# Warm-up matmuls on the tensor engine among the first projection jobs

A Trainium2 kernel in raw Bass, reviewed for correctness before it was run.

## The reference

~~~python
import numpy as np
import jax
import jax.numpy as jnp
def _softmax(x, axis=-1):
    return jax.nn.softmax(x, axis=axis)
def _gelu(x):
    return jax.nn.gelu(x, approximate=True)
def _silu(x):
    return jax.nn.silu(x)
def _sigmoid(x):
    return jax.nn.sigmoid(x)
def _layernorm(x, axis=-1, eps=1e-05):
    m = jnp.mean(x, axis=axis, keepdims=True)
    v = jnp.var(x, axis=axis, keepdims=True)
    return (x - m) / jnp.sqrt(v + eps)
def _scatter_add(tgt, idx, src, axis=0):
    return tgt.at[idx].add(src)
def _segment_sum(src, seg, n):
    return jax.ops.segment_sum(src, seg, n)
kernel_name = 'mk_seq_postln_d1_jaxref_r4_0ffbc5'
def setup_inputs(seed: int=0):
    np.random.seed(seed)
    _w = jnp.asarray
    def _L0_attn_setup():
        import math
        import jax, jax.numpy as jnp
        import numpy as np
        NUM_HEAD = 16
        EMB = 512
        HEAD_DIM = EMB // NUM_HEAD
        B, T = (2, 512)
        def get_slopes(n):
            start = 2 ** (-2 ** (-(math.log2(n) - 3)))
            return np.array([start * start ** i for i in range(n)], dtype=np.float32)
        key = jax.random.key(seed)
        ks = jax.random.split(key, 5)
        x = jax.random.normal(ks[0], (B, T, EMB), jnp.float32)
        def w(k, scale=0.02):
            return jax.random.normal(k, (EMB, EMB), jnp.float32) * scale
        return {'x': x, 'Wq': w(ks[1]), 'bq': jnp.zeros((EMB,), jnp.float32), 'Wk': w(ks[2]), 'bk': jnp.zeros((EMB,), jnp.float32), 'Wv': w(ks[3]), 'bv': jnp.zeros((EMB,), jnp.float32), 'Wo': w(ks[4], scale=0.02 / math.sqrt(24)), 'bo': jnp.zeros((EMB,), jnp.float32)}
    _L0_attn_in = _L0_attn_setup()
    def _L0_ffn_setup():
        import jax, jax.numpy as jnp
        import numpy as np
        D_MODEL = 512
        D_FF = 2048
        N_EXPERTS = 4
        B, S = (2, 512)
        key = jax.random.key(seed)
        ks = jax.random.split(key, 6)
        scale = 0.02
        return {'hidden_states': jax.random.normal(ks[0], (B, S, D_MODEL), dtype=jnp.float32), 'Wr': jax.random.normal(ks[1], (D_MODEL, N_EXPERTS), dtype=jnp.float32) * scale, 'br': jnp.zeros((N_EXPERTS,), dtype=jnp.float32), 'Wg': jax.random.normal(ks[2], (N_EXPERTS, D_MODEL, D_FF), dtype=jnp.float32) * scale, 'Wu': jax.random.normal(ks[3], (N_EXPERTS, D_MODEL, D_FF), dtype=jnp.float32) * scale, 'Wd': jax.random.normal(ks[4], (N_EXPERTS, D_FF, D_MODEL), dtype=jnp.float32) * scale}
    _L0_ffn_in = _L0_ffn_setup()
    _d = {'L0_attn_x': _L0_attn_in['x'], 'L0_attn_Wq': _L0_attn_in['Wq'], 'L0_attn_bq': _L0_attn_in['bq'], 'L0_attn_Wk': _L0_attn_in['Wk'], 'L0_attn_bk': _L0_attn_in['bk'], 'L0_attn_Wv': _L0_attn_in['Wv'], 'L0_attn_bv': _L0_attn_in['bv'], 'L0_attn_Wo': _L0_attn_in['Wo'], 'L0_attn_bo': _L0_attn_in['bo'], 'L0_ffn_Wr': _L0_ffn_in['Wr'], 'L0_ffn_br': _L0_ffn_in['br'], 'L0_ffn_Wg': _L0_ffn_in['Wg'], 'L0_ffn_Wu': _L0_ffn_in['Wu'], 'L0_ffn_Wd': _L0_ffn_in['Wd']}
    _x0 = _d['L0_attn_x']
    _d['L0_attn_x'] = jax.random.normal(jax.random.fold_in(jax.random.key(seed), 1), (4, 512, 512), dtype=_x0.dtype)
    del _x0
    return _d
def reference(L0_attn_x, L0_attn_Wq, L0_attn_bq, L0_attn_Wk, L0_attn_bk, L0_attn_Wv, L0_attn_bv, L0_attn_Wo, L0_attn_bo, L0_ffn_Wr, L0_ffn_br, L0_ffn_Wg, L0_ffn_Wu, L0_ffn_Wd):
    def _L0_attn_ref(x, Wq, bq, Wk, bk, Wv, bv, Wo, bo):
        import math
        import jax, jax.numpy as jnp
        import numpy as np
        NUM_HEAD = 16
        EMB = 512
        HEAD_DIM = EMB // NUM_HEAD
        B, T = (2, 512)
        def get_slopes(n):
            start = 2 ** (-2 ** (-(math.log2(n) - 3)))
            return np.array([start * start ** i for i in range(n)], dtype=np.float32)
        Bx, Tx, C = x.shape
        slopes = jnp.asarray(get_slopes(NUM_HEAD))
        def split_heads(y):
            return y.reshape(Bx, Tx, NUM_HEAD, HEAD_DIM).transpose(0, 2, 1, 3)
        q = split_heads(x @ Wq + bq)
        k = split_heads(x @ Wk + bk)
        v = split_heads(x @ Wv + bv)
        attn = jnp.einsum('bhqd,bhkd->bhqk', q, k) / jnp.sqrt(jnp.float32(HEAD_DIM))
        alibi = -slopes[:, None, None] * (Tx - 1 - jnp.arange(Tx, dtype=jnp.float32))[None, None, :]
        attn = attn + alibi
        causal = jnp.tril(jnp.ones((Tx, Tx), dtype=bool))[None, None]
        attn = jnp.where(causal, attn, jnp.finfo(jnp.float32).min)
        p = jax.nn.softmax(attn, axis=-1)
        out = jnp.einsum('bhqk,bhkd->bhqd', p, v).transpose(0, 2, 1, 3).reshape(Bx, Tx, C)
        return out @ Wo + bo
    def _L0_ffn_ref(hidden_states, Wr, br, Wg, Wu, Wd):
        import jax, jax.numpy as jnp
        import numpy as np
        D_MODEL = 512
        D_FF = 2048
        N_EXPERTS = 4
        B, S = (2, 512)
        b, s, d = hidden_states.shape
        x = hidden_states.reshape(-1, d)
        logits = x @ Wr + br
        probs = jax.nn.softmax(logits, axis=-1)
        top_w, top_idx = jax.lax.top_k(probs, 1)
        g = jnp.einsum('td,edf->tef', x, Wg)
        u = jnp.einsum('td,edf->tef', x, Wu)
        h = jax.nn.silu(g) * u
        y = jnp.einsum('tef,efd->ted', h, Wd)
        sel = jnp.take_along_axis(y, top_idx[:, :, None], axis=1)[:, 0]
        out = sel * top_w
        return out.reshape(b, s, d)
    x = L0_attn_x
    x = _layernorm(x + _L0_attn_ref(x, L0_attn_Wq, L0_attn_bq, L0_attn_Wk, L0_attn_bk, L0_attn_Wv, L0_attn_bv, L0_attn_Wo, L0_attn_bo), axis=-1)
    x = _layernorm(x + _L0_ffn_ref(x, L0_ffn_Wr, L0_ffn_br, L0_ffn_Wg, L0_ffn_Wu, L0_ffn_Wd), axis=-1)
    return x
_drawn_inputs = setup_inputs
def setup_inputs(seed=0):
    import zlib
    import numpy as np
    out = dict(_drawn_inputs(seed))
    spreads = {'L0_attn_bq': (0.0, 0.8),
     'L0_attn_bk': (0.0, 0.8),
     'L0_attn_bv': (0.0, 0.8),
     'L0_attn_bo': (0.0, 0.1),
     'L0_ffn_br': (0.0, 0.394)}
    factors = {'L0_attn_Wq': 8.0, 'L0_attn_Wk': 8.0, 'L0_attn_Wv': 4.601, 'L0_attn_Wo': 3.733}
    for name, (base, spread) in spreads.items():
        noise = np.random.default_rng([zlib.crc32(name.encode()), seed]).standard_normal(out[name].shape)
        drawn = base * np.exp(spread * noise) if base else spread * noise
        out[name] = jnp.asarray(drawn.astype(out[name].dtype))
    for name, factor in factors.items():
        out[name] = (out[name] * factor).astype(out[name].dtype)
    return out
~~~

## The kernel before

This version passed the check below.

Parts that the change does not touch are left out, as marked.

~~~python
import math
from collections import deque
from contextlib import ExitStack
import numpy as np
import concourse.bass as bass
from concourse import mybir
F32 = mybir.dt.float32
F32R = mybir.dt.float32r
I32 = mybir.dt.int32
U32 = mybir.dt.uint32
ALU = mybir.AluOpType
ACT = mybir.ActivationFunctionType
AX_X = mybir.AxisListType.X
P = 128
NB, SEQ, D = 4, 512, 512
NH = 16
HD = D // NH
GH = P // HD
KT = D // P
QT = SEQ // P
NG = NB * (NH // GH)
GPB = NH // GH
NT = NB * QT
NE, FF = 4, 2048
NS = NT + NE - 1
SW = NS + NS % 2
NC = FF // P
TRASH = 4096
VW = 2 * HD + 1
EPS = 1e-5
MASKED = -1e30
C_FULL, C_SLOT, C_TOKEN = 0, NT, NT + NS
C_QSCALE = C_TOKEN + NT
C_FIRST = C_QSCALE + KT
C_LANE = C_FIRST + SW + 1
N_SMALL = C_LANE + P
WK, WQ, WV, WO = range(4)
LOW, HIGH = {WQ: 0, WK: 3}, {WQ: 1, WK: 2}
LOW_PARTS = tuple(LOW.values())
STACKED = ((HIGH[WQ], HIGH[WK]), (LOW[WQ], HIGH[WK]), (HIGH[WQ], LOW[WK]))
FIRST = {WK: P, WQ: P, WV: 2 * P, WO: D}
QUERY_TILES = ((3,), (0, 1), (2,))
KEY_TILES = ((2,), (0,), (1, 3))
PER_HEAD = len(QUERY_TILES)
U = NB * NH * PER_HEAD
PER_GROUP = GH * PER_HEAD
T0 = NT - QT
LAST = NB - 1
DONE = (GPB - 1) * GH
AHEAD = 6
NUPS, NDS, NX = 2, 4, 3
LAG, VL = 7, 10
STEPS, WORK = U + VL, U + LAG
ROW_AT = LAG - PER_HEAD
NP, NSTK, NMAX = 4, 6, 3
CENTRE = 192
UP_STEPS = (14, 18)
DOWN_WITH = {2: (0,), 3: (1,), 4: (2,), 5: (3,), 6: (4,), 7: (5,), 8: (6,), 9: (7,)}
DOWN_AFTER = (8, 9)
PAIRS = [tuple(s for s in (s0, s0 + 1) if s < NS) for s0 in range(0, NS, 2)]
NPAIR = len(PAIRS)
U_BANKS, T_BANKS, D_BANKS = (0, 1, 7), (2, 3), (4, 5, 6)
SPLIT_BY = {0: "K", 1: "Q", 3: "V", 9: "bv_wo"}
EQ, DIFF, EXPD, MAX, POS, TILES, TMP, W, FULL, PAST = range(10)
R_DIFF, R_HOT, R_COUNT, R_PLACE, R_LANE = 3, 6, 11, 27, 28
R_ROWS = R_LANE + QT + 1
R_SLOT = R_ROWS + 3
R_OUT = R_SLOT + 4
def columns(n, part):
    return slice(FIRST[n], D) if part else slice(0, FIRST[n])
def part_of(n, m):
# ... lines 72 to 87 left out
def cost_of(job):
    kind, t = job[0], job[1]
    return {"xT": [53] * 4, "K": [213] * 12, "Q": [213] * 12, "V": [107] * 24, "bv_wo": [213] * 12,
            "OT": [53] * (3 if t // QT == LAST else 4), "OP": [213] * (9 if t // QT == LAST else 12),
            "x1t": [53] * 4, "logit": [107] * 8, "OT_last": [53] * 4, "OP_rest": [213] * 3}[kind]
# ... lines 93 to 114 left out
KQ_STEP, KQ_DUE = 2, 9
SHARE = ((370,) * GPB, (440, 580, 590, 450), (440, 580, 590, 450), (400, 440, 470, 500), (700,))
X_LOAD = 3
def make_plan():
    plan = Plan()
    first = [("xT", 0, k) for k in range(KT)] + [("K", 0), ("Q", 0), ("V", 0, 0), ("V", 0, 1)]
    for n, job in enumerate(first):
        plan.add(job, 2, n if job[0] == "xT" else None)
        plan.flushed[job] = 0
    ready = {("begun", "OP", -1), ("begun", "logit", -1)} | {("x", b, j) for b in range(2) for j in range(QT)} | {("read",) + job for job in first}
    queue, left, now_job, pending, later, over = deque(), [], None, [], deque(), 0
    fresh = []
    def needs(job):
        kind, t = job[0], job[1]
        if kind == "xT":
            return [("x", t, job[2])]
        if kind in ("K", "Q", "V"):
            group = t * 2 if kind == "V" else t
            return [("read", "xT", group // GPB, k) for k in range(KT)] + [("split", kind)]
        if kind == "OT":
            return [("o", t // QT * NH + (DONE if t // QT == LAST else NH) - 1), ("begun", "OP", t - 1)]
# ... lines 136 to 175 left out
    def rank(u, half, job):
# ... lines 177 to 180 left out
        if job[0] == "V" and g % GPB:
            return (3, 1, 3)[g % GPB - 1]
        return {"xT": 0, "OT": 0, "x1t": 1, "logit": 1 if g // GPB == LAST else 4}.get(job[0], 2)
    def kq_owed(g, u):
        later_kq = 2 * 12 * 213 if u - g * PER_GROUP < KQ_STEP and 0 < g < NG - 1 else 0
# ... lines 186 to 193 left out
    for u in range(STEPS):
# ... lines 195 to 207 left out
        if u < WORK:
# ... lines 209 to 224 left out
            for j in range(QT):
                if next_x and ("x", next_x, j) in ready and ("xT", next_x, j) not in turned:
                    turned.append(("xT", next_x, j))
                    queue.appendleft(turned[-1])
            if m == 0 and g and step == VL:
                queue.append(("V", g // 2 + 1, 0))
            if step == KQ_STEP and 0 < g < NG - 1:
                if g == 1:
                    queue.extend([("K", 2), ("Q", 2), ("V", 1, 0)])
                else:
                    first = [j for j in queue if j[0] == "xT" or m == 0 and j[0] == "V"]
                    for j in first:
                        queue.remove(j)
# ... lines 238 to 266 left out
def build(nc, x, Wq, bq, Wk, bk, Wv, bv, Wo, bo, Wr, br, Wg, Wu, Wd,
          c_ident, c_dist, c_before, c_small, c_qscale, out):
    SLOPE = slopes()
    plan = make_plan()
    x1_dram = nc.dram_tensor("x1_scratch", (NT * P, D), F32, kind="Internal").ap()
    x_rows = x.rearrange("b (t p) d -> b p t d", p=P)
    out_rows = out.rearrange("b t d -> (b t) d")
    with ExitStack() as ctx:
        ctx.enter_context(nc.allow_non_contiguous_dma(reason="small vectors laid across partitions"))
        def semaphore(name):
            return ctx.enter_context(nc.semaphore(name))
        banks = [ctx.enter_context(nc.psum_tensor(f"bank{i}", [P, 512], F32)) for i in range(8)]
# ... lines 279 to 319 left out
        p1 = Map(keep.at)
        w_hi = [p1.put(f"w_hi{n}", [P, KT, D], F32R) for n in range(3)]
        w_lo = [p1.put(f"w_lo{n}", [P, KT, D], F32R) for n in range(3)]
        after_kqv = p1.at
        w_hi.append(p1.put("w_hi3", [P, KT, D], F32R))
        w_lo.append(p1.put("w_lo3", [P, KT, D], F32R))
        dist = p1.put("dist", [P, SEQ], F32)
# ... lines 327 to 330 left out
        tile_counts = late.put("tile_counts", [P, 2, NT // 2 + NT, NE], F32)
        xT_hi = p1.put("xT_hi", [P, KT, SEQ], F32R)
        xT_lo = p1.put("xT_lo", [P, KT, SEQ], F32R)
        qk = p1.put("qk", [P, 4, SEQ], F32R)
# ... lines 335 to 382 left out
        s_x = [[semaphore(f"x_loaded{i}{j}") for j in range(QT)] for i in range(2)]
        s_qscale = semaphore("qscale_loaded")
        s_ident = semaphore("identity_loaded")
        s_const, s_const2 = semaphore("constants_loaded"), semaphore("late_constants_loaded")
        s_w = {(n, part): semaphore(f"w_loaded{n}{part}") for n in range(4) for part in range(1 if n == WO else 2)}
        s_x1 = [semaphore(f"x1_written{n}") for n in range(NX)]
        s_set = semaphore("constants_set")
        s_bq, s_wq = semaphore("bq_scaled"), semaphore("wq_scaled")
        s_wr_hi, s_wr = semaphore("wr_hi_done"), semaphore("wr_split")
        s_counting = semaphore("counting_matrices_set")
        s_whi, s_wlo, s_wlo1 = semaphore("w_hi_done"), semaphore("w_lo_done"), semaphore("w_lo_by_pool")
        s_wo_hi, s_wo = semaphore("wo_hi_done"), semaphore("wo_split")
        s_bv_hi, s_bv = semaphore("bv_hi_done"), semaphore("bv_split")
        s_xbo = semaphore("bias_added_to_x")
        s_stack = [semaphore(f"stacks_loaded{n}") for n in range(NSTK)]
        s_scores, s_biased = semaphore("scores_done"), semaphore("biased_done")
        s_maxT, s_maxrow = semaphore("maxima_turned"), semaphore("maxima_copied")
        s_rowin = [semaphore(f"maxima_stacked{n}") for n in range(2)]
        s_sT, s_exp, s_masked = semaphore("turned_scores_done"), semaphore("exp_done"), semaphore("masked")
        s_pThi, s_pTlo = semaphore("pT_hi_done"), semaphore("pT_lo_done")
        s_summed = semaphore("causal_summed")
        s_keyset, s_onesrow = semaphore("key_bias_set"), semaphore("row_of_ones_set")
        s_pv, s_pvhi, s_pvsum = semaphore("pv_done"), semaphore("pv_hi_copied"), semaphore("pv_summed")
        s_o, s_pvT, s_back = semaphore("o_done"), semaphore("pvT_copied"), semaphore("values_transposed")
        s_inv, s_vones = semaphore("row_inverse_done"), semaphore("ones_column_set")
        s_side, s_side_act, s_side_dve = semaphore("side_done"), semaphore("side_hi_taken"), semaphore("side_taken")
        s_logit0 = semaphore("logit_half_added")
        s_st, s_mv, s_ln = semaphore("stats_done"), semaphore("moments_done"), semaphore("row_normalised")
        s_var, s_rstd = semaphore("variance_guarded"), semaphore("rstd_done")
        s_lmean, s_lsq = semaphore("last_rows_mean"), semaphore("last_rows_squares")
        s_route = semaphore("routing_step")
        s_expd = semaphore("gate_exp_done")
        s_counts, s_rank, s_listed = semaphore("counts_done"), semaphore("ranks_done"), semaphore("slots_listed")
        s_placed = semaphore("weights_placed")
        s_upraw = [semaphore(f"up_raw_loaded{n}") for n in range(NUPS)]
        s_downraw = [semaphore(f"down_raw_loaded{n}") for n in range(NDS)]
        s_zeros = semaphore("tile_counts_padded")
        s_before = semaphore("earlier_tiles_counted")
        s_rows = [semaphore(f"rows_gathered{n}") for n in range(NS)]
        s_uphi, s_uplo, s_uplo_dve = semaphore("up_hi"), semaphore("up_lo_by_pool"), semaphore("up_lo_by_dve")
        s_dhi, s_dlo = semaphore("down_hi"), semaphore("down_lo")
        s_xsT, s_xsThi, s_xsTlo = semaphore("xsT"), semaphore("xsT_hi_done"), semaphore("xsT_lo_done")
        s_up, s_silu, s_h = semaphore("up_products"), semaphore("silu_done"), semaphore("h_done")
        s_hT, s_hThi, s_hTlo = semaphore("hT_done"), semaphore("hT_hi_done"), semaphore("hT_lo_done")
        s_down, s_y = semaphore("down_products"), semaphore("y_added")
        s_fst, s_fmv, s_fsq = semaphore("final_stats"), semaphore("final_moments"), semaphore("final_squares")
        s_fmean, s_fshift = semaphore("final_mean"), semaphore("final_shift")
        s_even, s_odd = semaphore("even_rows_done"), semaphore("odd_rows_done")
        s_fvar, s_frstd = semaphore("final_variance"), semaphore("final_rstd")
        s_out = semaphore("out_written")
        def done(*job):
            return plan.number[job]
        W_ORDER = [(WK, 0), (WQ, 0), (WV, 0), (WK, 1), (WQ, 1), (WV, 1)]
        w_count = {w: n + 1 for n, w in enumerate(W_ORDER)}
        xT_count = {b: max(done("xT", b, k) for k in range(KT)) for b in range(NB)}
        kqv_done = max(done("K", NG - 1), done("Q", NG - 1), done("V", NG // 2 - 1, 1))
        def stack_count(hd):
# ... lines 440 to 464 left out
        def sync(sp):
            def load_weight(n, part):
                cols = columns(n, part)
                w = {WK: Wk, WQ: Wq, WV: Wv, WO: Wo}[n]
                sp.dma_start(w_raw[:, n, :, cols],
                             w.rearrange("(k p) n -> p k n", p=P)[:, :, cols]).then_inc(s_w[n, part], 16)
            def load_x(b, j):
                sp.dma_start(x_tok[:, (b + 1) % 2, j, :], x_rows[b, :, j, :]).then_inc(s_x[b % 2][j], 16)
            def load_first_part(h, n, low):
                rows = slice(h * HD, (h + 1) * HD)
                for r, (q_part, k_part) in enumerate(STACKED):
                    part = k_part if n == WK else q_part
                    if (part in LOW_PARTS) == low:
                        sp.dma_start(stack[r * HD:(r + 1) * HD, h, 1 if n == WK else 0, :].bitcast(F32),
                                     qk[rows, part, :].bitcast(F32)).then_inc(s_stack[h], 16)
            def load_first_stack(h, n, job):
                sp.wait_ge(s_side_act, plan.act_number[job])
                load_first_part(h, n, False)
                sp.wait_ge(s_side_dve, plan.number[job])
                load_first_part(h, n, True)
            def load_stacks(hd):
                g, h = divmod(hd, GH)
# ... lines 487 to 522 left out
            for n, vec in enumerate((bk, bq, bv)):
                sp.dma_start(bias_col[:, n, :], vec.rearrange("(m p) -> p m", p=P)).then_inc(s_const, 16)
            load_weight(WK, 1)
            load_weight(WQ, 1)
            sp.dma_start(dist[:, :], c_dist).then_inc(s_const2, 16)
# ... lines 528 to 532 left out
            for h in (0, 1):
                load_first_stack(h, WK, ("K", 0))
            for h in (0, 1):
                load_first_stack(h, WQ, ("Q", 0))
# ... lines 537 to 575 left out
        def tensor(pe):
# ... lines 577 to 582 left out
            def side(job, i0, i1):
# ... lines 584 to 588 left out
                if i0 == 0 and prior is None and plan.number[job] > KT:
                    if plan.bank[job] < 4:
                        pe.wait_ge(s_biased, U)
                    else:
                        pe.wait_ge(s_exp, U)
                        pe.wait_ge(s_maxrow, NB * NH)
                if kind == "xT":
                    j = job[2]
                    if t == 0:
# ... lines 598 to 602 left out
                elif kind in ("K", "Q"):
                    n, m = {"K": WK, "Q": WQ}[kind], t % GPB
                    cols = slice(m * P, (m + 1) * P)
                    if i0 == 0:
                        pe.wait_ge(s_whi, w_count[n, part_of(n, m)])
                        if part_of(n, m) == 0:
                            pe.wait_ge(s_wlo, n + 1)
                        else:
                            pe.wait_ge(s_wlo1, n + 1)
                        pe.wait_ge(s_side_dve, xT_count[t // GPB])
                    mm = products(bank[:, :], lambda k: w_hi[n][:, k, cols], lambda k: w_lo[n][:, k, cols],
                                  lambda k: xT_hi[:, k, :], lambda k: xT_lo[:, k, :], range(KT), i0, i1)
                elif kind == "V":
                    half = job[2]
                    heads = slice(t * 2 * P % D, t * 2 * P % D + 2 * P)
                    if i0 == 0:
                        if heads.stop <= FIRST[WV]:
                            pe.wait_ge(s_whi, w_count[WV, 0])
                            pe.wait_ge(s_wlo, WV + 1)
                        else:
                            pe.wait_ge(s_whi, w_count[WV, 1])
                            pe.wait_ge(s_wlo1, WV + 1)
                        pe.wait_ge(s_side_dve, xT_count[t * 2 // GPB])
                    for n in range(2):
                        j = slice((2 * half + n) * P, (2 * half + n + 1) * P)
                        a, b = max(i0 - 12 * n, 0), min(i1 - 12 * n, 12)
                        if a < b:
                            mm = products(bank[:, n * 2 * P:(n + 1) * 2 * P],
                                          lambda k: xT_hi[:, k, j], lambda k: xT_lo[:, k, j],
                                          lambda k: w_hi[WV][:, k, heads], lambda k: w_lo[WV][:, k, heads], range(KT), a, b)
                elif kind == "bv_wo":
                    if i0 == 0:
                        pe.wait_ge(s_bv, 1)
                        pe.wait_ge(s_wo, 1)
                    mm = products(bank[:, :], lambda k: oT_hi[:, k, :], lambda k: oT_lo[:, k, :],
                                  lambda k: w_hi[WO][:, k, :], lambda k: w_lo[WO][:, k, :], range(KT), i0, i1)
                elif kind == "OT":
                    b, i = divmod(t, QT)
                    if i0 == 0:
                        pe.wait_ge(s_o, o_heads(t))
                    for k in range(i0, i1):
                        mm = pe.transpose(bank[:, k * P:(k + 1) * P], o_tok[:, b % 2, i, k * P:(k + 1) * P], ident[:, :])
                elif kind == "OT_last":
                    pe.wait_ge(s_o, NB * NH)
                    for i in range(QT):
                        mm = pe.transpose(bank[:, i * P:(i + 1) * P], o_tok[:, LAST % 2, i, (KT - 1) * P:], ident[:, :])
                elif kind == "OP":
                    if i0 == 0:
                        pe.wait_ge(s_side_dve, done("OT", t))
                        pe.wait_ge(s_wo, 1)
                    mm = products(bank[:, :], lambda k: oT_hi[:, k, :], lambda k: oT_lo[:, k, :],
                                  lambda k: w_hi[WO][:, k, :], lambda k: w_lo[WO][:, k, :],
                                  range(KT if t < T0 else KT - 1), i0, i1)
                elif kind == "OP_rest":
                    pe.wait_ge(s_side_dve, done("OT_last", 0))
                    mm = products(bank[:, :], lambda k: oT_hi[:, t % QT, :], lambda k: oT_lo[:, t % QT, :],
                                  lambda k: w_hi[WO][:, k, :], lambda k: w_lo[WO][:, k, :], [KT - 1], i0, i1)
                elif kind == "x1t":
                    if i0 == 0:
                        pe.wait_ge(s_ln, t + 1)
                    for k in range(i0, i1):
                        mm = pe.transpose(bank[:, k * P:(k + 1) * P], x1_row(t)[:, k * P:(k + 1) * P], ident[:, :])
                else:
                    w2 = wr_split[:, :, :, :].rearrange("p k s e -> p k (s e)")
                    if i0 == 0:
                        pe.wait_ge(s_side_dve, done("x1t", t))
                        pe.wait_ge(s_wr, 1)
                    for q in range(i0, i1):
                        k, st = q // 2, (x1T_hi, x1T_lo)[q % 2][x1T_at(t)]
                        mm = pe.matmul(bank[:, 0:2 * NE], st[:, k, :], w2[:, k, :], start=(q == 0), stop=(q == 2 * KT - 1))
                if i1 == len(cost_of(job)):
                    mm.then_inc(s_side, 1)
            def unit_scores(u):
                hd, n = divmod(u, PER_HEAD)
                slot, bank = hd % NSTK, banks[u % 2]
                if n == 0:
                    pe.wait_ge(s_stack[slot], stack_count(hd))
                if u >= 2:
                    pe.wait_ge(s_biased, u - 1)
                for i, at, width in spans(QUERY_TILES[n]):
                    mm = pe.matmul(bank[:, at:at + width], q_stack[0:3 * HD, slot, i * P:(i + 1) * P],
                                   k_stack[0:3 * HD, slot, 0:width], start=True, stop=True)
                mm.then_inc(s_scores, 1)
            def unit_turned(u):
                hd, n = divmod(u, PER_HEAD)
                slot, bank = hd % NSTK, banks[2 + u % 2]
                if n == 0:
                    pe.wait_ge(s_rowin[hd % 2], 16 * (hd // 2 + 1))
                if u == 0:
                    pe.wait_ge(s_onesrow, 1)
                if u >= 2:
                    pe.wait_ge(s_exp, u - 1)
                for j, at, width in key_spans(KEY_TILES[n]):
                    mm = pe.matmul(bank[:, at:at + width], k_stack[:, slot, j * P:(j + 1) * P], q_stack[:, slot, j * P:SEQ],
                                   start=True, stop=True)
                mm.then_inc(s_sT, 1)
            def row_of_maxima(hd):
                pe.wait_ge(s_biased, (hd + 1) * PER_HEAD)
                pe.transpose(banks[2 + (hd + 1) % 2][0:QT, 2 * P:3 * P], neg_max[:, hd % NMAX, :], ident[:, :]).then_inc(s_maxT, 1)
            def unit_values(u):
                hd, n = divmod(u, PER_HEAD)
                g, h = divmod(hd, GH)
                bank = banks[4 + hd % 2]
                pe.wait_ge(s_pTlo, u + 1)
                if u % (2 * PER_GROUP) == 0:
                    pe.wait_ge(s_side_dve, max(done("V", g // 2, 0), done("V", g // 2, 1)))
                if u == 0:
                    pe.wait_ge(s_vones, 2 * QT)
                if n == 0 and hd >= 2:
                    pe.wait_ge(s_pvsum, hd - 1)
                opens, closes = KEY_TILES[0][0], KEY_TILES[-1][-1]
                for j, at, _ in key_spans(KEY_TILES[n]):
                    for part in (pT_hi, pT_lo):
                        for c0, c1 in ((0, opens * P), (opens * P, SEQ)) if j == 0 and part is pT_hi else ((j * P, SEQ),):
                            mm = pe.matmul(bank[0:VW, c0:c1], v[:, g // 2 % 2, j, g % 2 * GH + h, :],
                                           part[:, u % NP, at + c0 - j * P:at + c1 - j * P],
                                           start=(j == opens and part is pT_hi), stop=(j == closes and part is pT_lo))
                mm.then_inc(s_pv, 1)
            def head_values(hd):
                bank = banks[4 + hd % 2]
                pe.wait_ge(s_pvT, hd + 1)
                for i in range(QT):
                    mm = pe.transpose(bank[:, i * VW:(i + 1) * VW], pvT[:, i * P:(i + 1) * P], ident[0:VW, 0:VW])
                mm.then_inc(s_back, 1)
            for job in list(plan.number)[0:KT + 4]:
                side(job, 0, len(cost_of(job)))
            for u in range(STEPS):
                if u < U:
                    unit_scores(u)
                if LAG <= u < U + LAG:
                    unit_turned(u - LAG)
                if is_head_step(u, ROW_AT):
                    row_of_maxima((u - ROW_AT) // PER_HEAD)
                if u < WORK:
                    for job, i0, i1 in plan.slices[u, 0]:
                        side(job, i0, i1)
                if u >= VL:
                    unit_values(u - VL)
                if u < WORK:
                    for job, i0, i1 in plan.slices[u, 1]:
                        side(job, i0, i1)
                if is_head_step(u, VL + PER_HEAD):
                    head_values((u - VL - PER_HEAD) // PER_HEAD)
            head_values(NB * NH - 1)
            def stay_awake(n):
                for _ in range(n):
                    pe.matmul(banks[4][:, :], up_w[0][0][:, 0, 0:P], up_w[0][0][:, 0:2, :].rearrange("p a f -> p (a f)"),
                              start=True, stop=True)
            pe.wait_ge(s_uphi, 2 * KT)
            pe.wait_ge(s_pvsum, NB * NH - 1)
            for job in plan.after_loop + plan.tail:
                side(job, 0, len(cost_of(job)))
                stay_awake({("OT", NT - 1): 6, ("OT_last", 0): 5, ("OP_rest", NT - 1): 7, ("x1t", T0 + 1): 9}.get(job, 0))
            pe.wait_ge(s_route, R_HOT)
            pe.wait_ge(s_counting, 1)
            hot = hot_pad[:, NT - 1:, :].rearrange("p t e -> p (t e)")
            pe.matmul(banks[1][:, 0:NT * NE], ones_r[:, :], hot, start=True, stop=True).then_inc(s_counts, 1)
            pe.matmul(banks[0][:, 0:NT * NE], before_r[:, :], hot, start=True, stop=True).then_inc(s_rank, 1)
            stay_awake(18)
            pe.wait_ge(s_placed, 2)
            for t in range(NT):
                if t % NB == 0:
                    pe.wait_ge(s_route, R_LANE + t // NB + 1)
                mm = pe.matmul(banks[2][:, 0:3 * SW], lane_hot[:, t, :], placed[:, t, :, :].rearrange("p k s -> p (k s)"),
                               start=(t == 0), stop=(t == NT - 1))
            mm.then_inc(s_listed, 1)
            stay_awake(28)
            registers = {}
            def split_rows(s):
                bank = banks[4 + s % 3]
                pe.wait_ge(s_rows[s], 16)
                if s >= 3:
                    pe.wait_ge(s_xsTlo, s - 2)
                for k in range(KT):
                    mm = pe.transpose(bank[:, k * P:(k + 1) * P], y[:, s, k * P:(k + 1) * P], ident[:, :])
                mm.then_inc(s_xsT, 1)
            def up_pair(c, pr):
                idx = c * NPAIR + pr
                bank = banks[U_BANKS[idx % 3]]
                if c == 0:
                    for s in (PAIRS[pr] if pr == 0 else ()) + (PAIRS[pr + 1] if pr + 1 < NPAIR else ()):
                        split_rows(s)
                if idx >= 3:
                    pe.wait_ge(s_h, idx - 2)
                if pr == 0:
                    pe.wait_ge(s_uphi, (c + 1) * NE * KT)
                    pe.wait_ge(s_uplo, up_pool_count(c, NE - 1))
                    if c:
                        pe.wait_ge(s_uplo_dve, c)
                for n, s in enumerate(PAIRS[pr]):
                    if c == 0:
                        pe.wait_ge(s_xsTlo, s + 1)
                        if s == 0:
                            pe.wait_ge(s_route, R_SLOT)
                        registers[s] = pe.alloc_register(f"slot{s}_expert")
                        pe.load(registers[s], slot_expert[0:1, s:s + 1])
                    at = pe.snap(registers[s], min_val=0, max_val=(NE - 1) * 2 * P) * 1
                    seq = [(a, w, k) for k in range(KT) for a, w in ((xsT_hi, 0), (xsT_lo, 0), (xsT_hi, 1))]
                    for q, (a, w, k) in enumerate(seq):
                        mm = pe.matmul(bank[:, n * 2 * P:(n + 1) * 2 * P], a[:, s, k, :],
                                       up_w[w][k][:, :, :].rearrange("p a f -> p (a f)")[:, bass.ds(at, 2 * P)],
                                       start=(q == 0), stop=(q == len(seq) - 1))
                mm.then_inc(s_up, 1)
            def transpose_pair(c, pr):
                idx = c * NPAIR + pr
                bank = banks[T_BANKS[idx % 2]]
                pe.wait_ge(s_h, idx + 1)
                if idx >= 2:
                    pe.wait_ge(s_hTlo, idx - 1)
                for n in range(len(PAIRS[pr])):
                    mm = pe.transpose(bank[:, n * P:(n + 1) * P], h_tok[:, idx % 2, n, :], ident[:, :])
                mm.then_inc(s_hT, 1)
            def down_slot(c, s):
                idx = c * NS + s
                bank = banks[D_BANKS[idx % 3]]
                pe.wait_ge(s_hTlo, c * NPAIR + s // 2 + 1)
                if idx >= 3:
                    pe.wait_ge(s_y, idx - 2)
                if s == 0:
                    pe.wait_ge(s_dlo, (c + 1) * NE)
                at = pe.snap(registers[s], min_val=0, max_val=(NE - 1) * 2 * P) * (D // (2 * P))
                for q, (a, w) in enumerate(((hT_hi, 0), (hT_lo, 0), (hT_hi, 1))):
                    mm = pe.matmul(bank[:, :], a[:, s, :],
                                   down_w[w][:, :, :].rearrange("p a f -> p (a f)")[:, bass.ds(at, D)],
                                   start=(q == 0), stop=(q == 2))
                mm.then_inc(s_down, 1)
            for c in range(NC - 1):
                for pr in range(NPAIR):
                    up_pair(c, pr)
                    if pr >= 1:
                        transpose_pair(c, pr - 1)
                for s in range(NS):
                    down_slot(c, s)
                    if s == 1:
                        transpose_pair(c, NPAIR - 1)
            for pr in range(NPAIR):
                up_pair(NC - 1, pr)
                if pr >= 1:
                    transpose_pair(NC - 1, pr - 1)
                for done_pr in DOWN_WITH.get(pr, ()):
                    for s in PAIRS[done_pr]:
                        down_slot(NC - 1, s)
            transpose_pair(NC - 1, NPAIR - 1)
            for pr in DOWN_AFTER:
                for s in PAIRS[pr]:
                    down_slot(NC - 1, s)
        def scalar(act):
            def split_weight(n, part):
                cols = columns(n, part)
                if n == WQ:
                    act.wait_ge(s_wq, part + 1)
                else:
                    act.wait_ge(s_w[n, part], 16)
                act.activation(w_hi[n][:, :, cols], w_raw[:, n, :, cols], ACT.Copy).then_inc(s_whi, 1)
            def take(job):
                if job not in plan.act_number:
# ... lines 859 to 861 left out
                act.wait_ge(s_side, plan.number[job])
                if kind == "xT":
                    if t:
                        act.wait_ge(s_side, max(done("K", t * GPB - 1), done("Q", t * GPB - 1), done("V", t * GPB // 2 - 1, 1)))
                    hi = act.activation(xT_hi[:, :, job[2] * P:(job[2] + 1) * P],
                                        bank[:, :].rearrange("p (k n) -> p k n", k=KT), ACT.Copy)
                elif kind in ("K", "Q"):
                    n, m = {"K": WK, "Q": WQ}[kind], t % GPB
                    if t == 0:
                        act.wait_ge(s_const, 16 * 4)
# ... lines 872 to 932 left out
            def split_up(c, e):
# ... lines 934 to 939 left out
                for k in range(KT):
                    act.activation(up_w[0][k][:, e, :], up_raw[:, idx % NUPS, k, :, :].rearrange("p g f -> p (g f)"),
                                   ACT.Copy).then_inc(s_uphi, 1)
            for n, W_ in ((WK, Wk), (WQ, Wq)):
                act.dma_start(w_raw[:, n, :, columns(n, 0)],
                              W_.rearrange("(k p) n -> p k n", p=P)[:, :, columns(n, 0)]).then_inc(s_w[n, 0], 16)
            act.dma_start(qscale[:, :], c_qscale).then_inc(s_qscale, 16)
            act.dma_start(w_raw[:, WV, :, columns(WV, 0)],
                          Wv.rearrange("(k p) n -> p k n", p=P)[:, :, columns(WV, 0)]).then_inc(s_w[WV, 0], 16)
            split_weight(WK, 0)
            for k in range(KT):
                take(("xT", 0, k))
            split_weight(WQ, 0)
            take(("K", 0))
            split_weight(WV, 0)
            take(("Q", 0))
            split_weight(WK, 1)
            split_weight(WQ, 1)
            act.wait_ge(s_side_dve, done("Q", 0))
# ... lines 959 to 1079 left out
        def vector(dve):
            def split_weight(n):
                cols = columns(n, 0)
                dve.wait_ge(s_whi, w_count[n, 0])
                dve.tensor_tensor(w_lo[n][:, :, cols], w_raw[:, n, :, cols], w_hi[n][:, :, cols].bitcast(F32),
                                  ALU.subtract).then_inc(s_wlo, 1)
            def take(job):
# ... lines 1087 to 1090 left out
                else:
                    dve.wait_ge(s_side, plan.number[job])
                if kind == "xT":
                    rows = slice(job[2] * P, (job[2] + 1) * P)
                    lo = dve.tensor_tensor(xT_lo[:, :, rows], bank[:, :].rearrange("p (k n) -> p k n", k=KT),
                                           xT_hi[:, :, rows].bitcast(F32), ALU.subtract)
                elif kind in ("K", "Q"):
                    n, m = {"K": WK, "Q": WQ}[kind], t % GPB
                    lo = dve.scalar_tensor_tensor(qk[:, LOW[n], :], bank[:, :], bias_col[:, n, m:m + 1],
                                                  qk[:, HIGH[n], :].bitcast(F32), ALU.add, ALU.subtract)
# ... lines 1101 to 1173 left out
            dve.memset(k_stack[3 * HD:, :, :].bitcast(F32), 1.0).then_inc(s_onesrow, 1)
            split_weight(WK)
            for k in range(KT):
                take(("xT", 0, k))
            split_weight(WQ)
            take(("K", 0))
# ... lines 1180 to 1367 left out
        def gpsimd(pool):
# ... lines 1369 to 1378 left out
            def scale_q(part):
                cols = columns(WQ, part)
                pool.wait_ge(s_w[WQ, part], 16)
                pool.tensor_tensor(w_raw[:, WQ, :, cols], w_raw[:, WQ, :, cols],
                                   qscale[:, cols].unsqueeze(1).to_broadcast([P, KT, cols.stop - cols.start]),
                                   ALU.mult).then_inc(s_wq, 1)
            def split_weight(n):
                cols = columns(n, 1)
                pool.wait_ge(s_whi, w_count[n, 1])
                pool.tensor_tensor(w_lo[n][:, :, cols], w_raw[:, n, :, cols], w_hi[n][:, :, cols].bitcast(F32),
                                   ALU.subtract).then_inc(s_wlo1, 1)
            pool.wait_ge(s_qscale, 16)
# ... lines 1391 to 1399 left out
            scale_q(1)
            split_weight(WK)
            split_weight(WQ)
            pool.wait_ge(s_ident, 16)
# ... lines 1404 to 1409 left out
            pool.wait_ge(s_w[WO, 0], 16)
            pool.tensor_copy(w_hi[WO][:, :, :], w_raw[:, WO, :, :]).then_inc(s_wo_hi, 1)
            pool.wait_ge(s_wo_hi, 1)
            pool.tensor_tensor(w_lo[WO][:, :, :], w_raw[:, WO, :, :], w_hi[WO][:, :, :].bitcast(F32),
                               ALU.subtract).then_inc(s_wo, 1)
            pool.wait_ge(s_const2, 16 * 5)
# ... lines 1416 to 1557 left out
_INS = ["x", "Wq", "bq", "Wk", "bk", "Wv", "bv", "Wo", "bo"]
_FFN = ["Wr", "br", "Wg", "Wu", "Wd"]
# ... lines 1560 to 1578 left out
def kernel(**inputs):
# ... lines 1580 to 1584 left out
    for name, a in named + list(constants().items()):
        a = np.ascontiguousarray(a)
        arrays[f"in_{name}_dram"] = a
        args.append(nc.dram_tensor(f"in_{name}_dram", a.shape, mybir.dt.from_np(a.dtype), kind="ExternalInput").ap())
    out = nc.dram_tensor("out_dram", (NB, SEQ, D), F32, kind="ExternalOutput").ap()
# ... lines 1590 to 1593 left out
~~~

## The change

The change fills two early waits of the tensor engine with dummy matmuls, so that its clock is up by the time the attention loop begins. Three 512-column products on the first key-weight columns follow the four transposes of batch 0. Ten products on the transposed input follow the first key projection. All of them go to bank 0, which the scores need only later, and their results are never read.

~~~diff
--- before.py
+++ after.py
@@ -723,10 +723,18 @@
                 pe.wait_ge(s_pvT, hd + 1)
                 for i in range(QT):
                     mm = pe.transpose(bank[:, i * VW:(i + 1) * VW], pvT[:, i * P:(i + 1) * P], ident[0:VW, 0:VW])
                 mm.then_inc(s_back, 1)
+            def wake(n, columns):
+                for _ in range(n):
+                    pe.matmul(banks[0][:, :], w_hi[WK][:, 0, 0:P], columns, start=True, stop=True)
             for job in list(plan.number)[0:KT + 4]:
                 side(job, 0, len(cost_of(job)))
+                if job == ("xT", 0, KT - 1):
+                    pe.wait_ge(s_whi, w_count[WK, 0])
+                    wake(3, w_hi[WK][:, :, 0:P])
+                if job == ("K", 0):
+                    wake(10, xT_hi[:, 0, :])
             for u in range(STEPS):
                 if u < U:
                     unit_scores(u)
                 if LAG <= u < U + LAG:
~~~

## The check

The check is the build for the chip, then a run in the instruction-level simulator with its race detector on. The run must end, and the outputs must be finite and agree with the reference within bounds. The ways it can end:

A. it passes
B. a data race: two accesses to the same memory (SBUF, PSUM or DRAM) that nothing orders, a PSUM bank conflict among them
C. a semaphore race: a wait that different increments can meet, or an increment or clear that is not ordered with a wait and can change what the wait sees
D. deadlock or hang: instructions wait on each other for ever, whether the build finds the cycle, the simulator stops, or the run times out
E. NaN or inf turns up in an output or on the way
F. wrong values: finite, but they differ from the reference by more than the check allows
G. a read of memory that was never written or still holds another tile's data, or an access out of bounds
H. the build refuses the kernel: no space, an operand or instruction that the hardware rules do not allow, or a check of the builder such as low-precision accumulation
I. the chip stops the program with an error

## The review, before the run

**What the change adds.** `wake` issues full-bank matmuls, `pe.matmul(banks[0][:, :], w_hi[WK][:, 0, 0:P], columns, start=True, stop=True)`. It adds one wait, `pe.wait_ge(s_whi, w_count[WK, 0])`, and no increments. Each burst raises two questions: are its operands written, and is bank 0 free?

**Operands.**
- Burst 1 reads `w_hi[WK][:, 0, 0:P]` and `w_hi[WK][:, :, 0:P]`. `FIRST[WK]` is P, so `split_weight(WK, 0)` writes exactly columns 0:128 of all four k-slices. `w_count[WK, 0]` is 1 and that activation is the first `s_whi` increment. Safe.
- Burst 2 reads `xT_hi[:, 0, :]`. Job K 0 has already waited for `s_side_dve` at `xT_count[0]`. The vector engine's xT result reads `xT_hi`, so the whole tile is written. Safe.
- The moving view in burst 1 is [128, 4, 128] against an output of [128, 512]. Both have 512 free elements and fit one bank. Other calls flatten their operand first, so a shape check is a small risk.
- The dtypes match those of `products`. The parameter `columns` hides the module function only inside `wake`.

**Semaphores.** Scalar's `split_weight(WK, 0)` depends only on its own weight DMA, so the new wait ends. `s_side` numbering is unchanged because `wake` increments nothing. No deadlock or ambiguous wait appears.

**Who owns bank 0.** The bank map is in omitted lines, so it has to be inferred.
- The plan gives the four xT jobs indices 0..3: `plan.add(job, 2, n if job[0] == "xT" else None)`. K, Q and V then rotate over two.
- In `side`, a job with no prior user and number above KT waits on `s_biased` when `plan.bank[job] < 4`. Otherwise it waits on `s_exp` and `s_maxrow`.
- Scores, drained by `s_biased`, live in `banks[u % 2]`. Turned scores and maxima live in banks 2 and 3. Values live in 4 and 5. That leaves 6 and 7 for side jobs during the loop.
- The test fits only if the index is not the physical bank: 0,1 → 6,7; 2,3 → 0,1; 4,5 → 2,3. If the index were physical, K 0 in bank 6 would have no prior user and would wait for all of `s_exp` at start-up.
- The exemption `plan.number[job] > KT` also says that four xT jobs start in four fresh banks.

So xT 0 to 3 sit in banks 6, 7, 0 and 1, and bank 0 holds xT 2 (or xT 3 if the pair is swapped).

**Burst 1 against the readers of that bank.** Scalar runs `split_weight(WK, 0)`, which raises `s_whi` to 1, and only then `take(("xT", 0, k))` for k = 0..3. Its xT branch reads `bank[:, :]` into `xT_hi`. Vector later reads the same bank to form `xT_lo`.

The tensor engine finishes the transposes, passes `s_whi >= 1`, and writes all of bank 0. That increment precedes scalar's take of xT 2, so it cannot order the write after the read. Vector's read comes later still, and no wait on `s_side_act` or `s_side_dve` stands before the burst. The first such wait is in K 0, after the burst.

The tensor write and the scalar and vector reads of bank 0 are therefore unordered. In time they fall close together, since all three matmuls can issue while scalar is on xT 0. The Trainium skill's PSUM page says two engines on the same bank and quadrant must be kept apart by semaphores. The overwritten rows would also spoil K, Q and V of batch 0, but the race detector should report first.

**Burst 2.** K 0 has waited for all four vector takes, each of which follows the scalar take, so bank 0 is drained. `unit_scores(0)` overwrites it later on the same engine with `start=True`. Safe.

**Why the earlier version was sound.** Its next bank 0 write was `unit_scores(0)`. That is held by `s_stack`, which needs K 0 and Q 0 and hence every xT take.

**Numerics.** The dummy results are finite and never read on purpose.

**Least trust:** the first `wake(3, ...)`, guarded only by `s_whi`. The remaining doubt is the hidden bank map; with xT in banks 4..7 the change would pass.

A 13%, B 77%, C 1%, D 1%, E 1%, F 3%, G 1%, H 3%, I 0%

Forecast: B

## The result

The version failed with a data race.

~~~text
PsumBankConflict: PSUM bank conflict (core 0): PE WRITE(bank0) and the earlier Activation READ(bank0) both use PSUM bank 0, partitions 0-31, and nothing orders them: the earlier instruction is Activation instruction #8 and engine PE is only synchronized with Activation instructions through #5. Two engines may not access one 2048-byte PSUM bank within the same 32-partition quadrant at the same time, reads included and whether or not their bytes overlap (here partitions 0-127 on Activation and 0-127 on PE): the bank is one single-ported RAM per partition and the hardware does not arbitrate. On trn2 the NEFF runs to completion and NRT reports TRAINIUM_NC_ERROR_TYPE_PSUM_COLLISION (NRT_EXEC_COMPLETED_WITH_ERR, code 1004), a colliding read can return corrupted data and a colliding Activation or DVE write is mostly dropped; measured for every pairing of a PE write, an Activation read or write and a DVE read or write in one block, clean across quadrants and across banks. Order the two with a semaphore wait, or put them on different banks. (neuron-cc's scheduler fences such pairs, in a pass concourse does not run; Tile serializes the accesses to each PSUM bank.)
Prior Instruction I-2601 : ACT Activation wait:S[side_done]>=3 out=[dt.float32r@xT_hi_90_set+256:[[2048, 128], [512, 4], [1, 128]]] in=[dt.float32@bank0_set:[[512, 128], [1, 512]], 0, 1, 0] func=ActivationFunctionType.Copy  update:S[side_hi_taken]++1
Current Instruction I-6337 :  PE Matmult wait:S[w_hi_done]>=1 out=[dt.float32@bank0_set:[[512, 128], [1, 512]]] in=[dt.float32r@w_hi0_77_set:[[2048, 128], [512, 4], [1, 128]], dt.float32r@w_hi0_77_set:[[2048, 128], [1, 128]]] start_tensor_calc=True stop_tensor_calc=True tile_size=(128, 128) tile_position=(0, 0) 
~~~

## The repair

A later version passed the same check. Against the failing version:

~~~diff
--- before.py
+++ after.py
@@ -718,28 +718,30 @@
                                            part[:, u % NP, at + c0 - j * P:at + c1 - j * P],
                                            start=(j == opens and part is pT_hi), stop=(j == closes and part is pT_lo))
                 mm.then_inc(s_pv, 1)
             def head_values(hd):
                 bank = banks[4 + hd % 2]
                 pe.wait_ge(s_pvT, hd + 1)
                 for i in range(QT):
                     mm = pe.transpose(bank[:, i * VW:(i + 1) * VW], pvT[:, i * P:(i + 1) * P], ident[0:VW, 0:VW])
                 mm.then_inc(s_back, 1)
-            def wake(n, columns):
+            def wake(n, job, columns):
+                if plan.before[job] is not None:
+                    pe.wait_ge(s_side_dve, plan.number[plan.before[job]])
                 for _ in range(n):
-                    pe.matmul(banks[0][:, :], w_hi[WK][:, 0, 0:P], columns, start=True, stop=True)
+                    pe.matmul(side_banks[plan.bank[job]][:, :], w_hi[WK][:, 0, 0:P], columns, start=True, stop=True)
             for job in list(plan.number)[0:KT + 4]:
+                if job == ("K", 0):
+                    pe.wait_ge(s_whi, w_count[WK, 0])
+                    wake(3, job, w_hi[WK][:, :, 0:P])
+                if job == ("Q", 0):
+                    wake(10, job, xT_hi[:, 0, :])
                 side(job, 0, len(cost_of(job)))
-                if job == ("xT", 0, KT - 1):
-                    pe.wait_ge(s_whi, w_count[WK, 0])
-                    wake(3, w_hi[WK][:, :, 0:P])
-                if job == ("K", 0):
-                    wake(10, xT_hi[:, 0, :])
             for u in range(STEPS):
                 if u < U:
                     unit_scores(u)
                 if LAG <= u < U + LAG:
                     unit_turned(u - LAG)
                 if is_head_step(u, ROW_AT):
                     row_of_maxima((u - ROW_AT) // PER_HEAD)
                 if u < WORK:
                     for job, i0, i1 in plan.slices[u, 0]:
~~~

## Why

**The fault.** The first burst writes a bank without waiting for the reads of what that bank holds. Two added lines cause it. The matmul target is `banks[0][:, :]`, and the only guard before it is `pe.wait_ge(s_whi, w_count[WK, 0])`. That wait protects the operands. It says nothing about who still needs bank 0.

**What was in bank 0.** The message names the earlier access as a scalar activation that reads `bank0` and waits for `side_done` >= 3. It writes `xT_hi` at offset 256 in the innermost dimension. `take` writes columns `job[2] * P` onward, and 256 = 2 × 128, so this is job ("xT", 0, 2). It is the third side job, which agrees with the wait on 3.

**Why the wait does not order it.** The scalar stream begins with four `act.dma_start` calls, which count as #1 to #4. `split_weight(WK, 0)` is #5 and carries the first `s_whi` increment. The loop `for k in range(KT): take(("xT", 0, k))` then gives #6, #7, #8 and #9.

The tool reports the tensor engine as synchronized "through #5" and the conflicting read as "#8". Those are exactly the split and the take of xT 2. The count assumes that the left-out lines put no instruction before these.

On the tensor engine the order is:
1. Four transposes, xT 0 to 3.
2. The wait for `s_whi` >= 1.
3. Three matmuls into bank 0.
4. K 0, whose `pe.wait_ge(s_side_dve, xT_count[t // GPB])` is the first visible wait that covers the reads of all four xT banks.

The burst sits one step too early for the wait that would have protected it. The vector engine's subtraction for xT 2 reads the same bank and is equally unordered with the burst. The tool stopped at the scalar read, so that second conflict is not shown.

**The repair.** Two parts of `wake` work together.
- The target becomes `side_banks[plan.bank[job]][:, :]`, the bank of the job that comes next.
- `pe.wait_ge(s_side_dve, plan.number[plan.before[job]])` runs where `plan.before[job]` is not None and holds the burst until the vector engine has taken that bank's previous job. The vector take uses `xT_hi`, which the scalar take writes, so both readers are finished.

The job itself then overwrites the dummy results on the same engine. This is a cure: the write now waits on the last reader of the bank it touches.

Moving the two `if` blocks above `side` changes no order. "After xT 3" and "before K 0" are the same place, and so are "after K 0" and "before Q 0". The move only makes the condition name the job whose bank is borrowed. The `s_whi` wait stays and still guards the operands.

**The second burst.** Ten matmuls into bank 0 after K 0 were already ordered after the xT takes, because K 0 had waited for all four vector takes. They spare K 0's own result if K 0 does not itself use bank 0, which the printed lines do not show directly. Moving them to Q 0's bank is consistent with the new rule, but the printed evidence does not show that it was needed. A version that repairs only the first burst is not run.

**Not settled.** The printed lines do not show which banks K 0 and Q 0 use, nor which xT job each waits for. Whether the simulated values would have come out wrong is also unknown, since the run stopped at the conflict.

## On a chip

It can fail there too: the Trainium skill's PSUM page says that a tensor-engine write and a scalar or vector access in one bank and quadrant at the same time raise a collision error, the run ends with status 1004, and colliding reads mostly return wrong data. By the code, even without an overlap in time, a burst that lands before the scalar or vector take replaces the transposed input, which would spoil K, Q and V for batch 0. This was not run on a chip.

## The review in hindsight

The review was right in both letter and cause. The deciding step was to ask where in the scalar stream the awaited increment sits: "That increment precedes scalar's take of xT 2, so it cannot order the write after the read." The tool's #5 and #8 say the same.

The bank map was hidden, and the review recovered the part that mattered from the `plan.bank[job] < 4` test and the `KT` exemption. The message confirms xT 2 in bank 0. The other places in that map remain inferred.

One sentence is weaker than the rest: "In time they fall close together" is a timing claim with no figures behind it. The argument did not need it, because the conflict follows from the missing order alone.

## What to carry to other kernels

A dummy matmul is a real PSUM write, even if nobody reads its result. Before adding one, list every access of another engine to the target bank and find waits that cover each of them, and see that no accumulation group is still open in it; a wait that makes the operands ready does not by itself free the destination. To see what a semaphore value raised by a compute instruction orders on that instruction's own engine, find the instruction that raises it and check whether the compute reader in question comes before or after it in that engine's stream. The repair here borrows the bank of the next job and waits on that bank's previous user.
